# A change to a kernel

A Trainium2 kernel in raw Bass. Each change is traced through the code before it is run; then its result is given, and at the end why.

## The inputs

From the reference program:

~~~python
kernel_name = 'mk_vit_tower_d1_tok_img1024_r4_1e1252'
~~~

The reference program's inputs, by name, type and shape:

~~~text
x: float32 [8, 3, 256, 256]
L0_tok_scharr: float32 [2, 1, 3, 3]
L0_attn_norm1_w: float32 [256]
L0_attn_norm1_b: float32 [256]
L0_attn_norm2_w: float32 [256]
L0_attn_norm2_b: float32 [256]
L0_attn_wq: float32 [256, 256]
L0_attn_wk: float32 [256, 256]
L0_attn_wv: float32 [256, 256]
L0_attn_wo: float32 [256, 256]
L0_attn_w1: float32 [1024, 256]
L0_attn_b1: float32 [1024]
L0_attn_w2: float32 [256, 1024]
L0_attn_b2: float32 [256]
L0_attn_ls1: float32 [256]
L0_attn_ls2: float32 [256]
L0_ffn_gate_w: float32 [16, 256]
L0_ffn_w1: float32 [16, 128, 256]
L0_ffn_w3: float32 [16, 128, 256]
L0_ffn_w2: float32 [16, 256, 128]
L0_ffn_sw1: float32 [128, 256]
L0_ffn_sw3: float32 [128, 256]
L0_ffn_sw2: float32 [256, 128]
~~~

## The kernel

This version passes the check below. Parts that the changes do not touch are left out, as marked.

~~~python
from contextlib import ExitStack
import numpy as np
import concourse.bass as bass
from concourse import mybir
F32 = mybir.dt.float32
F32R = mybir.dt.float32r
I32 = mybir.dt.int32
BF16 = mybir.dt.bfloat16
ALU = mybir.AluOpType
ACT = mybir.ActivationFunctionType
AX = mybir.AxisListType
P = 128
NIMG, NCH, D = 8, 3, 256
T = 256
NT = T // P
# ... lines 16 to 22 stand in the diff
EXPERTS, HID, TOPK = 16, 128, 4
BLK = 512
NBLK = NIMG * T // BLK
BT = BLK // P
GRAY = (0.2989, 0.587, 0.114)
EPS = 1e-5
ROOT_BITS = float(0x5F3759DF)
MASKED = -1e30
# ... lines 31 to 40 stand in the diff
w1_high w1_low w2_high w2_low ffn1_done gelu_done hidden_high hidden_low ffn2_done ffn_bias ffn_scaled h3_ready stats3 mv3 vars3 root3 xf_ready
xfT_done xfT_copied xfT_low gate_high gate_low gate_done gate_max gate_shift gate_exp top_ready keys_set keys_ready replaced picked
sum_ready inv_ready combine_ready we_high we_low moe_h_done silu_done prod_ready hid_high hid_low moe_out_done acc_ready out_stored
""".split()
def build(nc, x, shift, scharr_rows, scharr, ident, ident16, mask0, mask1, rope_cos_t, rope_sin_t,
          wqkT, wvT, woT, ls1_rows, n1w, n1b, n2w, n2b, w1T, b1, w2T, b2_rows, ls2_rows,
          gateT, e13T, e2T, out):
    with ExitStack() as ctx:
        def sb(name, shape, dt=F32, until=ctx):
            return until.enter_context(nc.sbuf_tensor(name, shape, dt))
        def ps(name, shape):
            return ctx.enter_context(nc.psum_tensor(name, shape, F32))
        sem = {n: ctx.enter_context(nc.semaphore(n)) for n in STAGES}
        idf = sb("idf", [P, P])
# ... lines 55 to 68 stand in the diff
        b2 = sb("b2", [P, D])
        norm_wb = sb("norm_wb", [P, 4, KC])
        w1 = sb("w1", [P, KC, FFN])
        b1c = sb("b1c", [P, FC])
        w2 = sb("w2", [P, FC, D])
        gate = sb("gate", [P, KC, EXPERTS])
# ... lines 75 to 82 stand in the diff
        root3 = sb("root3", [P, 3, 1, TILES])
        with ExitStack() as phase:
            xin = sb("xin", [P, 2, NCH, NT, D], until=phase)
            gray = sb("gray", [P, 2, NT, D + 2], until=phase)
            halo = sb("halo", [3, 2, NT, D], until=phase)
            edge = sb("edge", [P, 2, NT, D], until=phase)
            xhat = sb("xhat", [P, NT, D], until=phase)
# ... lines 90 to 99 stand in the diff
            rinv = sb("rinv", [P, NG, NT, 4], until=phase)
            AO = sb("AO", [P, 2, NT, D], until=phase)
            aoT = sb("aoT", [P, KC, T], until=phase)
            wos = sb("wos", [P, NT, D], until=phase)
            xhat2 = sb("xhat2", [P, NT, D], until=phase)
            h2 = sb("h2", [P, KC, T], until=phase)
            stats = sb("stats", [P, 2, NT, 6], until=phase)
            mv = sb("mv", [P, 2, NT, 2], until=phase)
            vars1 = sb("vars1", [P, 2, NT], until=phase)
# ... lines 109 to 114 stand in the diff
            w2high = sb("w2high", [P, FC, D], F32R, phase)
            w2low = sb("w2low", [P, FC, D], F32R, phase)
            G = sb("G", [P, 2, FC, BLK], F32R, phase)
            Glow = sb("Glow", [P, 2, FC, BLK], F32R, phase)
            gelu = sb("gelu", [P, 2, BLK], until=phase)
            fb = sb("fb", [P, 2, 2, D], until=phase)
            fs = sb("fs", [P, 2, 2, D], until=phase)
# ... lines 122 to 128 left out
        keys = sb("keys", [P, TILES, 8])
# ... lines 130 to 143 left out
        S, TP, O, Fb = bank[0:3], bank[3:5], bank[5], bank[6:8]
        Ov = O[:, 0:NT * 4 * (HD + 1)].rearrange("p (t h d) -> p t h d", t=NT, h=4)
        def w(eng, signal, value):
            if not (isinstance(value, int) and value <= 0):
                eng.wait_ge(signal, value)
# ... lines 149 to 160 left out
        def at(n, count):
            return slice(n, n + count) if isinstance(n, int) else bass.ds(n, count)
        xv = x.rearrange("i c (t p) d -> p i c t d", p=P)
        ov = out.rearrange("i (t p) d -> p (i t) d", p=P)
        x_loaded = (sem["x_loaded0"], sem["x_loaded1"])
        halo_loaded = (sem["halo_loaded0"], sem["halo_loaded1"])
        w_loaded = (sem["w_loaded0"], sem["w_loaded1"])
        Y = [bank[4], bank[5]]
# ... lines 169 to 171 left out
        CREDIT_XFT, CREDIT_HIDDEN, CREDIT_HID, CREDIT_LOW = 2, 2, 2, 1
        block = ctx.enter_context(nc.Block())
        @block.sync
        def _(sp):
# ... lines 176 to 187 left out
            for dst, src in filters:
                sp.dma_start(dst, src).then_inc(sem["filter_loaded"], 16)
            sp.wait_ge(sem["memset_done"], 1)
            for t in range(NT):
                dy, col = (2, P - 1) if t == 0 else (0, 0)
                for f in range(2):
                    sp.dma_start(halo_band[:, f, t, col:col + 1],
                                 scharr[f, 0, dy:dy + 1, :].rearrange("a d -> d a")
                                 ).then_inc(sem["halo_band_loaded"], 16)
            for dst, src in first_constants:
                sp.dma_start(dst, src).then_inc(sem["const_a"], 16)
            load_x(1, 1)
            load_halo(0, 0)
            for dst, src in later_constants:
                sp.dma_start(dst, src).then_inc(sem["const_b"], 16)
            def load_expert(e, u):
# ... lines 204 to 216 stand in the diff
            load_expert(EXPERTS, 0)
            for b in range(NBLK):
                sp.wait_ge(sem["acc_ready"], CREDIT_ACC + BT * (NBLK * EXPERTS + b + 1))
                sp.dma_start(ov[:, BT * b:BT * b + BT], Hb[:, BT * b:BT * b + BT]).then_inc(sem["out_stored"], 16)
            sp.wait_ge(sem["out_stored"], 16 * NBLK)
# ... lines 222 to 227 stand in the diff
            def make_gray(i, u):
                w(pool, sem["conv_done"], 2 * (i - 1))
                wait_apart(pool, x_loaded[u], 8 * NCH * (i - u) + 16 * NCH, sem["pool_carrier"])
                g = gray[:, u, :, 1:D + 1]
                for c in range(NCH):
                    pool.tensor_scalar(xin[:, u, c], xin[:, u, c], GRAY[c], None, ALU.mult).then_inc(sem["gray_part"], 1)
                pool.wait_ge(sem["gray_part"], 4 * i + 3)
                pool.tensor_tensor(g, xin[:, u, 0], xin[:, u, 1], ALU.add).then_inc(sem["gray_part"], 1)
                pool.wait_ge(sem["gray_part"], 4 * i + 4)
# ... lines 237 to 251 stand in the diff
                pool.tensor_tensor(XTlow[:, :, at_l], h2[:], XT[:, :, at_l].bitcast(F32), ALU.subtract
                                   ).then_inc(sem["h2T_low"], 1)
            def step(i, u, front, tail, gray_next):
# ... lines 255 to 273 stand in the diff
                step(2 * j + 2, 0, True, True, True)
            step(NIMG - 3, 1, True, True, True)
# ... lines 276 to 286 stand in the diff
                for u in range(2):
                    for f in range(FC):
                        pool.wait_ge(sem["hidden_high"], FC * (2 * j + u) + f + 1)
                        pool.tensor_tensor(Glow[:, u, f], gelu[:, f % 2], G[:, u, f].bitcast(F32), ALU.subtract
                                           ).then_inc(sem["hidden_low"], 1)
            def weights_low(e, u, part):
                pool.wait_ge(sem["we_high"], 2 * e + part + 1)
                whole, high, low = ((w13, w13high, w13low), (we2, we2high, we2low))[part]
# ... lines 295 to 302 left out
            pool.sem_inc(sem["hid_low"], CREDIT_HID)
# ... lines 304 to 312 left out
        def _(pe):
            def in_parts(pe, dst, factors, first=True, last=True):
                factors = [(tuple(a), tuple(b)) for a, b in factors]
                steps = ([(a[0], y) for a, b in factors for y in b] + [(a[1], b[0]) for a, b in factors])
                for n, (left, right) in enumerate(steps):
                    mm = pe.matmul(dst, left, right, start=(first and n == 0), stop=(last and n == len(steps) - 1))
# ... lines 319 to 326 stand in the diff
                    for t in range(NT):
                        mm = pe.matmul(Fb[f][:, t * D:t * D + D], halo_band[:, f, t],
                                       halo[:, v, t],
                                       start=False, stop=(t == NT - 1))
                    mm.then_inc(sem["conv_done"], 1)
            def turn(dst, src):
                for c in range(KC):
                    for t in range(NT):
                        mm = pe.transpose(dst[:, c * T + t * P:c * T + t * P + P], src[:, t, c * P:c * P + P], idf[:])
                return mm
            def project(dst, src, weights):
                for t in range(NT):
                    for c in range(KC):
                        mm = pe.matmul(dst[:, t * D:t * D + D], src[:, c, t * P:t * P + P], weights[:, c],
                                       start=(c == 0), stop=(c == KC - 1))
                return mm
            def norm_turn(m):
                pe.wait_ge(sem["xhat_ready"], NT * (m + 1))
                w(pe, sem["aoT_copied"], m - 1)
                turn(Fb[0], xhat).then_inc(sem["xT_done"], 1)
            def project_qk(m, t):
                if t == 0:
                    pe.wait_ge(sem["hT_ready"], KC * (m + 1))
                    w(pe, sem["wo_scaled"], m - 1)
                for c in range(KC):
                    mm = pe.matmul(Fb[1 - t][:], hT[:, c, t * P:t * P + P], wqk[:, c],
                                   start=(c == 0), stop=(c == KC - 1))
                mm.then_inc(sem["qk_done"], 1)
            def project_v(m):
# ... lines 356 to 375 stand in the diff
                if front:
                    pe.wait_ge(sem["abs_ready"], 2 * (l + 3))
                else:
                    pe.wait_ge(sem["h2_ready"], KC * l)
                turn(Fb[0], AO[:, v]).then_inc(sem["aoT_done"], 1)
            def project_out(l):
                pe.wait_ge(sem["aoT_copied"], l + 1)
                project(Fb[1], aoT, wo).then_inc(sem["wo_done"], 1)
            def norm2_turn(l, front):
                pe.wait_ge(sem["xhat2_ready"], NT * (l + 1))
                if front:
                    pe.wait_ge(sem["rope_terms"], 6 * (l + 3))
                turn(Fb[0], xhat2).then_inc(sem["x2T_done"], 1)
# ... lines 389 to 406 stand in the diff
                w(pe, sem["pT_copied"], UNITS * i + n - 1)
# ... lines 408 to 413 stand in the diff
                if k == 0:
                    w(pe, sem["ao_ready"], NG * i + g)
# ... lines 416 to 427 stand in the diff
                scores(i, u, 0)
                scores(i, u, 1)
                for n in range(UNITS):
                    if n + 2 < UNITS:
                        scores(i, u, n + 2)
                    if front and n == 0:
# ... lines 434 to 438 left out
                    if front and n == 3:
                        norm_turn(i + 1)
                    if front and n == 4:
                        project_qk(i + 1, 0)
                        project_qk(i + 1, 1)
                    if front and n == 5:
                        project_v(i + 1)
# ... lines 446 to 452 stand in the diff
                attend(i, u, UNITS - 1)
            pe.wait_ge(sem["const_a"], 16 * len(first_constants))
            pe.wait_ge(sem["band_ready"], 6)
            pe.wait_ge(sem["halo_band_loaded"], 16 * 4)
            conv(0, 0)
            norm_turn(0)
# ... lines 459 to 465 stand in the diff
            with pe.Fori(0, (NIMG - 2) // 2) as j:
                step(2 * j + 1, 1, True, True)
                step(2 * j + 2, 0, True, True)
            step(NIMG - 1, 1, False, True)
            heads_out(NIMG - 1, 1, False)
            project_out(NIMG - 1)
            norm2_turn(NIMG - 1, False)
            def ffn(b, u):
                for f in range(FC):
                    pe.wait_ge(sem["gelu_done"], CREDIT_GELU + FC * b + f - 3)
                    mm = in_parts(pe, bank[f % 4][:], (
                        ((part[:, c, f * P:f * P + P] for part in (w1high, w1low)),
                         (part[:, c, at(b * BLK, BLK)] for part in (XT, XTlow))) for c in range(KC)))
                    mm.then_inc(sem["ffn1_done"], 1)
                for half in range(2):
                    pe.wait_ge(sem["ffn_bias"], CREDIT_BIAS + 2 * b + half - 1)
                    for f in range(FC):
                        if half == 0:
                            pe.wait_ge(sem["hidden_low"], CREDIT_HIDDEN + FC * b + f + 1)
                        for t in range(2):
                            k = (2 * half + t) * P
                            mm = in_parts(pe, Y[half][:, t * D:t * D + D], [
# ... lines 488 to 490 left out
                    mm.then_inc(sem["ffn2_done"], 1)
            pe.sem_inc(sem["ffn2_done"], CREDIT_FFN2)
            pe.wait_ge(sem["h2T_low"], CREDIT_LOW + NIMG)
# ... lines 494 to 506 left out
            for k in range(TILES):
                mm = in_parts(pe, gate_bank[:, k * EXPERTS:k * EXPERTS + EXPERTS], (
# ... lines 509 to 511 left out
            def moe_hidden(n, q, e):
# ... lines 513 to 516 left out
                for which in range(2):
                    mm = in_parts(pe, bank[2 * which + q % 2][:], (
# ... lines 519 to 521 left out
            def moe_out(n, q, e):
# ... lines 523 to 525 left out
                for half in range(2):
                    pe.wait_ge(sem["acc_ready"], CREDIT_ACC + BT * (n - 2) + 2 * half + 2)
                    for t in range(2):
                        k = (2 * half + t) * P
                        mm = in_parts(pe, bank[4 + 2 * (q % 2) + half][:, t * D:t * D + D], [
                            ((part[:, q % 2, k:k + P] for part in (hidhigh, hidlow)),
                             (part[:, q // NBLK] for part in (we2high, we2low)))])
                    mm.then_inc(sem["moe_out_done"], 1)
            pe.sem_inc(sem["moe_out_done"], CREDIT_OUT)
# ... lines 535 to 544 left out
        def _(act):
# ... lines 546 to 551 left out
            def norm_copy(m):
                act.wait_ge(sem["xT_done"], m + 1)
                w(act, sem["v_done"], m)
                for c in range(KC):
                    act.activation(hT[:, c], Fb[0][:, c * T:c * T + T], ACT.Identity,
                                   scale=norm_wb[:, 0, c:c + 1], bias=norm_wb[:, 1, c:c + 1]).then_inc(sem["hT_ready"], 1)
            def v_copy(m, v):
                act.wait_ge(sem["v_done"], m + 1)
# ... lines 560 to 569 stand in the diff
                act.activation(aoT[:], Fb[0][:].rearrange("p (c k) -> p c k", c=KC), ACT.Identity
                               ).then_inc(sem["aoT_copied"], 1)
            def norm2_copy(l):
                act.wait_ge(sem["x2T_done"], l + 1)
                act.wait_ge(sem["h2T_low"], CREDIT_LOW + l)
                for c in range(KC):
                    act.activation(h2[:, c], Fb[0][:, c * T:c * T + T], ACT.Identity,
                                   scale=norm_wb[:, 2, c:c + 1], bias=norm_wb[:, 3, c:c + 1]).then_inc(sem["h2_ready"], 1)
                act.wait_ge(sem["h2_ready"], KC * (l + 1))
                act.activation(XT[:, :, at(l * T, T)], h2[:], ACT.Identity).then_inc(sem["h2T_ready"], 1)
            def exps(i, u, n):
                k = n % 3
                heads, keys = (4, P) if k == 0 else (2, 2 * P)
# ... lines 583 to 588 left out
            def step(i, u, front, tail):
                for n in range(UNITS):
                    exps(i, u, n)
                    if front and n == 0:
# ... lines 593 to 595 left out
                    if front and n == 3:
                        norm_copy(i + 1)
                    if front and n == 5:
# ... lines 599 to 613 stand in the diff
                step(2 * j + 1, 1, True, True)
                step(2 * j + 2, 0, True, True)
            act.wait_ge(sem["conv_done"], 2 * NIMG)
            act.wait_ge(sem["h_ready"], NIMG)
            act.wait_ge(sem["v_done"], NIMG)
            act.wait_ge(sem["rope_ready"], NT * NIMG)
            act.activation(w1high[:], w1[:], ACT.Identity).then_inc(sem["w1_high"], 1)
            act.activation(w2high[:], w2[:], ACT.Identity).then_inc(sem["w2_high"], 1)
# ... lines 622 to 624 left out
            act.wait_ge(sem["h2T_low"], CREDIT_LOW + NIMG)
            act.sem_inc(sem["gelu_done"], CREDIT_GELU)
            with act.Fori(0, NBLK // 2) as j:
                for u in range(2):
                    b = 2 * j + u
                    act.wait_ge(sem["ffn2_done"], CREDIT_FFN2 + 2 * (b - 1))
                    for f in range(FC):
# ... lines 632 to 636 left out
                        act.activation(G[:, u, f], gelu[:, f % 2], ACT.Identity).then_inc(sem["hidden_high"], 1)
            def weights_high(e, u):
                act.wait_ge(w_loaded[u], 16 * (e - u) + 32)
                act.wait_ge(sem["moe_out_done"], CREDIT_OUT + 2 * NBLK * (e - 1))
                act.activation(w13high[:, u], w13[:, u], ACT.Identity).then_inc(sem["we_high"], 1)
                act.activation(we2high[:, u], we2[:, u], ACT.Identity).then_inc(sem["we_high"], 1)
            act.wait_ge(sem["xf_ready"], 1)
            act.activation(gatehigh[:], gate[:], ACT.Identity).then_inc(sem["gate_high"], 1)
            act.activation(w13high[:, 0], w13[:, 0], ACT.Identity).then_inc(sem["we_high"], 1)
            act.activation(we2high[:, 0], we2[:, 0], ACT.Identity).then_inc(sem["we_high"], 1)
            with act.Fori(0, NIMG // 2) as j:
                for u in range(2):
                    k = 2 * j + u
                    act.wait_ge(sem["xfT_done"], k + 1)
                    act.activation(XT[:, :, at(k * T, T)], bank[u][:].rearrange("p (c k) -> p c k", c=KC),
                                   ACT.Identity).then_inc(sem["xfT_copied"], 1)
            act.wait_ge(sem["gate_shift"], 1)
            act.activation(gexp[:, :, 0:EXPERTS], gsh[:], ACT.Exp).then_inc(sem["gate_exp"], 1)
            def gated(n, q):
# ... lines 656 to 660 left out
                act.activation(hidhigh[:, q % 2], hid[:, q % 2], ACT.Identity).then_inc(sem["hid_high"], 1)
# ... lines 662 to 670 left out
        def _(dve):
            def norm_stats(k, m, src, counted, found):
                for t in range(NT):
                    dve.bn_stats(stats[:, k, t], src(t)).then_inc(counted, 1)
                wait_apart(dve, counted, NT * (m + 1), sem["dve_carrier"])
                for t in range(NT):
                    dve.bn_aggr(mv[:, k, t], stats[:, k, t]).then_inc(found, 1)
            def inverse_root(v, r, m, done):
# ... lines 679 to 681 left out
                for it in range(3):
# ... lines 683 to 686 left out
                    dve.tensor_tensor(b, a, y, ALU.mult).then_inc(done, 1)
# ... lines 688 to 691 left out
            def tile_of(buf, m):
                return lambda t: buf[:, at(NT * m + t, 1)].rearrange("p a d -> p (a d)")
            def edge_sum(m):
                dve.wait_ge(sem["abs_ready"], 2 * (m + 1))
                dve.tensor_tensor(Hb[:, at(NT * m, NT)], edge[:, 0], edge[:, 1], ALU.add).then_inc(sem["h_ready"], 1)
                wait_apart(dve, sem["h_ready"], m + 1, sem["dve_carrier"])
                norm_stats(0, m, tile_of(Hb, m), sem["stats1"], sem["mv1"])
            def first_norms(m):
                v = mv[:, 0, :, 1]
                dve.wait_ge(sem["mv1"], NT * (m + 1))
                dve.tensor_scalar(vars1[:, 0], v, EPS, None, ALU.add).then_inc(sem["vars1"], 1)
                dve.tensor_scalar(vars1[:, 1], v, 1.0 + EPS, EPS * EPS, ALU.mult, ALU.add
# ... lines 704 to 713 stand in the diff
                                      root1[:, 0, 1, t:t + 1], ALU.subtract, ALU.mult).then_inc(sem["xhat_ready"], 1)
            def rope(m, t):
                dve.wait_ge(sem["qk_done"], NT * m + t + 1)
                w(dve, sem["rope_ready"], NT * (m - 1) + t + 1)
                qk = Fb[1 - t][:].rearrange("p (a h d) -> p a h d", a=2, h=HEADS)
                half = HD // 2
                cos = cosT[:, t].unsqueeze(2).broadcast_to([P, 2, HEADS, HD])
                sin = sinT[:, t].unsqueeze(2).broadcast_to([P, 2, HEADS, HD])
                dve.tensor_tensor(rcos[:, t], qk, cos, ALU.mult).then_inc(sem["rope_terms"], 1)
                dve.tensor_tensor(rsin[:, t, :, :, 0:half], qk[:, :, :, half:HD], sin[:, :, :, 0:half], ALU.mult
                                  ).then_inc(sem["rope_terms"], 1)
# ... lines 725 to 733 stand in the diff
                dve.tensor_tensor(wos[:], Fb[1][:].rearrange("p (t d) -> p t d", t=NT),
# ... lines 735 to 748 stand in the diff
                heads = 4 if k == 0 else 2
                dve.wait_ge(sem["scores_done"], UNITS * i + n + 1)
                dve.tensor_reduce(negmax[:, u, n, 0:heads], S[k][:].rearrange("p (h k) -> p h k", h=heads),
                                  AX.X, ALU.max, negate=True).then_inc(sem["negmax_ready"], 1)
            def pT_copy(i, n):
                dve.wait_ge(sem["pT_done"], UNITS * i + n + 1)
                w(dve, sem["pv_done"], UNITS * i + n - 2)
                dve.tensor_copy(pT[:, n % 3], TP[n % 2][:].rearrange("p (q k) -> p q k", q=4)).then_inc(sem["pT_copied"], 1)
            def divide(i, u, g):
# ... lines 758 to 764 stand in the diff
                row_max(i, u, 0)
                row_max(i, u, 1)
                for n in range(UNITS):
                    if n + 2 < UNITS:
                        row_max(i, u, n + 2)
                    if front and n == 0:
# ... lines 771 to 773 left out
                    if front and n == 2:
# ... lines 775 to 778 left out
                        second_stats(i - 1)
                    if front and n in (4, 5):
# ... lines 781 to 788 stand in the diff
                divide(i, u, NG - 1)
            dve.wait_ge(sem["filter_loaded"], 16 * len(filters))
            for dy in range(3):
                if dy:
                    dve.wait_ge(sem["band_part"], 6 * dy)
                for f in range(2):
                    for dx in range(3):
# ... lines 796 to 798 left out
                        if dy == 0:
                            dve.tensor_scalar(o, shf[:, dy], tap, None, ALU.mult).then_inc(done, 1)
                        else:
                            dve.scalar_tensor_tensor(out=o, in0=shf[:, dy], scalar=tap, in1=o,
                                                     op0=ALU.mult, op1=ALU.add).then_inc(done, 1)
# ... lines 804 to 814 stand in the diff
                step(2 * j + 1, 1, True, True)
                step(2 * j + 2, 0, True, True)
            step(NIMG - 1, 1, False, True)
            scale_out(NIMG - 1)
# ... lines 819 to 825 stand in the diff
                    dve.wait_ge(sem["ffn2_done"], CREDIT_FFN2 + r + 1)
                    y = fb[:, q % 2]
                    dve.tensor_tensor(y, Y[q % 2][:].rearrange("p (t d) -> p t d", t=2),
                                      b2[:].unsqueeze(1).broadcast_to([P, 2, D]), ALU.add).then_inc(sem["ffn_bias"], 1)
                    dve.wait_ge(sem["ffn_bias"], CREDIT_BIAS + r + 1)
                    dve.tensor_tensor(fs[:, q % 2], y, ls2[:].unsqueeze(1).broadcast_to([P, 2, D]),
                                      ALU.mult).then_inc(sem["ffn_scaled"], 1)
                    dve.wait_ge(sem["ffn_scaled"], r + 1)
                    h = Hb[:, at(2 * r, 2)]
                    dve.tensor_tensor(h, h, fs[:, q % 2], ALU.add).then_inc(sem["h3_ready"], 1)
                    wait_apart(dve, sem["h3_ready"], r + 1, sem["dve_carrier"])
                    for t in range(2):
                        dve.bn_stats(stats3[:, at(2 * r + t, 1)].rearrange("p a d -> p (a d)"),
                                     tile_of(Hb, r)(t)).then_inc(sem["stats3"], 1)
            dve.wait_ge(sem["stats3"], TILES)
            for k in range(TILES):
                dve.bn_aggr(mv3[:, k], stats3[:, k]).then_inc(sem["mv3"], 1)
            dve.wait_ge(sem["mv3"], TILES)
            dve.tensor_scalar(vars3[:, 0], mv3[:, :, 1], EPS, None, ALU.add).then_inc(sem["vars3"], 1)
            dve.wait_ge(sem["vars3"], 1)
            inverse_root(vars3[:], root3, 0, sem["root3"])
            dve.sem_inc(sem["xfT_low"], CREDIT_XFT)
            def low_part(k):
                dve.wait_ge(sem["xfT_copied"], k + 1)
                tokens = slice(k * T, k * T + T)
                dve.tensor_tensor(XTlow[:, :, tokens], bank[k % 2][:].rearrange("p (c k) -> p c k", c=KC),
                                  XT[:, :, tokens].bitcast(F32), ALU.subtract).then_inc(sem["xfT_low"], 1)
# ... lines 853 to 971 left out
~~~

## The check

Each version is built for the chip and then run in the instruction-level simulator with its race detector on. The run must end, and the outputs must be finite and agree with the reference within bounds. A version can fail by a data race, a semaphore race, a deadlock, NaN or inf, wrong values, a read of memory that it has not written, or a refusal by the build. The simulator fills memory that was never written with NaN and refuses most reads of bytes that still belong to an earlier tile. The race detector takes semaphore waits and drains, with what follows from them, as order. Queue order serves between TensorE's matmuls and transposes, except in the row-tile case below; on another engine it does not order a compute instruction's write after an earlier compute instruction's read, whatever the distance. It also counts as data races, when nothing orders them, two engines on one PSUM bank and 32-partition quadrant, reads included; two matmuls from different row tiles of one tiling mode into one bank and quadrant; and two Pool instructions in which different Q7 cores both read or both write the same 16 partitions, the cores being counted from each operand's start partition. A wait on an engine's compute instruction covers its earlier compute instructions. Most reads of SBUF or PSUM bytes last written under another tensor's name are refused, padding included.

## Change 1, to the kernel above

~~~diff
--- before.py
+++ after.py
@@ -16,7 +16,9 @@
 KC = D // P
 TILES = NIMG * NT
 HEADS, HD = 16, 16
-PAD = 32
+PARTS = 4
+PAIRS = HEADS // 2
+ROWS = PARTS * HD
 WINDOW = 125
 FFN = 1024
 FC = FFN // P
@@ -31,10 +33,10 @@
 NG = 4
 UNITS = 3 * NG
 STAGES = """
-x_loaded0 x_loaded1 halo_loaded0 halo_loaded1 halo_band_loaded filter_loaded const_a const_b w_loaded0 w_loaded1 memset_done pool_carrier dve_carrier pad_zero
+x_loaded0 x_loaded1 halo_loaded0 halo_loaded1 halo_band_loaded filter_loaded const_a const_b w_loaded0 w_loaded1 memset_done pool_carrier dve_carrier ones_set
 gray_part gray_ready band_part band_ready conv_done abs_ready h_ready
 stats1 mv1 vars1 root1 x1_ready xhat_ready
-xT_done hT_ready qk_done v_done rope_terms rope_ready v_ready qkT_done qkT_act qkT_dve
+xT_done hT_ready qk_done v_done rope_terms rope_ready rope_high rope_low v_ready qkT_done qkT_act qkT_dve
 scores_done negmax_ready exp_done pT_done pT_copied pv_done recip_ready ao_ready
 aoT_done aoT_copied wo_done wo_scaled x2_ready base_ready
 stats2 mv2 vars2 root2 xhat2_ready x2T_done h2_ready h2T_ready h2T_low
@@ -55,14 +57,6 @@
         idb = sb("idb", [P, P], BF16)
         msk0 = sb("msk0", [P, P], BF16)
         msk1 = sb("msk1", [P, 2 * P], BF16)
-        cosT = sb("cosT", [P, NT, 2, HD])
-        sinT = sb("sinT", [P, NT, 2, HD])
-        shf = sb("shf", [P, 3, P])
-        schr = sb("schr", [P, 18])
-        band = sb("band", [P, 2, 3, P])
-        halo_band = sb("halo_band", [3, 2, NT, P])
-        wqk = sb("wqk", [P, KC, 2 * D])
-        wv = sb("wv", [P, KC, D])
         wo = sb("wo", [P, KC, D])
         ls1 = sb("ls1", [P, D])
         ls2 = sb("ls2", [P, D])
@@ -75,8 +69,6 @@
         Hb = sb("Hb", [P, TILES, D])
         XT = sb("XT", [P, KC, NIMG * T], F32R)
         XTlow = sb("XTlow", [P, KC, NIMG * T], F32R)
-        w13 = sb("w13", [P, 2, KC, 2 * HID])
-        we2 = sb("we2", [P, 2, D])
         stats3 = sb("stats3", [P, TILES, 6])
         mv3 = sb("mv3", [P, TILES, 2])
         vars3 = sb("vars3", [P, 1, TILES])
@@ -90,10 +82,20 @@
             hT = sb("hT", [P, KC, T], until=phase)
             rcos = sb("rcos", [P, 2, 2, HEADS, HD], until=phase)
             rsin = sb("rsin", [P, 2, 2, HEADS, HD], until=phase)
-            X1 = sb("X1", [P, TILES, D], until=phase)
-            qkp = sb("qkp", [P, NT, 2, HEADS, PAD], until=phase)
+            cosT = sb("cosT", [P, NT, 2, HD], until=phase)
+            sinT = sb("sinT", [P, NT, 2, HD], until=phase)
+            shf = sb("shf", [P, 3, P], until=phase)
+            schr = sb("schr", [P, 18], until=phase)
+            band = sb("band", [P, 2, 3, P], until=phase)
+            halo_band = sb("halo_band", [3, 2, NT, P], until=phase)
+            wqk = sb("wqk", [P, KC, 2 * D], until=phase)
+            wv = sb("wv", [P, KC, D], until=phase)
+            x1 = sb("x1", [P, 2, NT, D], until=phase)
+            x2 = sb("x2", [P, NT, D], until=phase)
+            qkr = sb("qkr", [P, NT, 2, HEADS, HD], until=phase)
+            qks = sb("qks", [P, NT, 2, HEADS, PARTS, HD], F32R, phase)
             V = sb("V", [P, 2, NT, HEADS, HD + 1], until=phase)
-            QKT = sb("QKT", [P, 2, 2, NG, T], until=phase)
+            QKT = sb("QKT", [P, 2, 2, PAIRS, T], F32R, phase)
             negmax = sb("negmax", [P, 2, UNITS, 4], until=phase)
             prob = sb("prob", [P, 2, 512], until=phase)
             pT = sb("pT", [P, 3, 4, P], until=phase)
@@ -109,6 +111,8 @@
             vars2 = sb("vars2", [P, 1, NT], until=phase)
             root1 = sb("root1", [P, 3, 2, NT], until=phase)
             root2 = sb("root2", [P, 3, 1, NT], until=phase)
+        w13 = sb("w13", [P, 2, KC, 2 * HID])
+        we2 = sb("we2", [P, 2, D])
         with ExitStack() as phase:
             w1high = sb("w1high", [P, KC, FFN], F32R, phase)
             w1low = sb("w1low", [P, KC, FFN], F32R, phase)
@@ -204,13 +208,13 @@
                 w(sp, sem["we_low"], 2 * (e - 1))
                 sp.dma_start(w13[:, u], e13T[:, at(e, 1)].rearrange("p e c h -> p (e c) h")).then_inc(w_loaded[u], 16)
                 sp.dma_start(we2[:, u], e2T[:, at(e, 1)].rearrange("p e d -> p (e d)")).then_inc(w_loaded[u], 16)
-            load_expert(0, 0)
-            load_expert(1, 1)
             load_halo(1, 1)
             with sp.Fori(1, NIMG // 2) as j:
                 for u in range(2):
                     load_x(2 * j + u, u)
                     load_halo(2 * j + u, u)
+            load_expert(0, 0)
+            load_expert(1, 1)
             with sp.Fori(1, EXPERTS // 2) as j:
                 for u in range(2):
                     load_expert(2 * j + u, u)
@@ -222,6 +226,7 @@
         @block.gpsimd
         def _(pool):
             pool.sem_inc(sem["h2T_low"], CREDIT_LOW)
+            pool.sem_inc(sem["base_ready"], CREDIT_LOW)
             pool.memset(halo_band[:], 0.0).then_inc(sem["memset_done"], 1)
             pool.memset(gray[:], 0.0).then_inc(sem["memset_done"], 1)
             pool.wait_ge(sem["memset_done"], 2)
@@ -237,15 +242,20 @@
                 pool.tensor_tensor(g, g, xin[:, u, 2], ALU.add).then_inc(sem["gray_ready"], 1)
             def rope_add(m, t):
                 pool.wait_ge(sem["rope_terms"], 3 * (NT * m + t + 1))
-                w(pool, sem["qkT_done"], 4 * m)
-                pool.tensor_tensor(qkp[:, t, :, :, 0:HD], rcos[:, t], rsin[:, t], ALU.add).then_inc(sem["rope_ready"], 1)
-            def residual(l):
+                w(pool, sem["rope_low"], 4 * (m - 1) + 2 * t + 2)
+                pool.tensor_tensor(qkr[:, t], rcos[:, t], rsin[:, t], ALU.add).then_inc(sem["rope_ready"], 1)
+            def rope_low(m, t):
+                for qk, (high, low) in enumerate(((slice(0, 4, 2), slice(1, 4, 2)), (slice(0, 2), slice(2, 4)))):
+                    pool.wait_ge(sem["rope_high"], 4 * m + 2 * t + qk + 1)
+                    pool.tensor_tensor(qks[:, t, qk, :, low], qkr[:, t, qk].unsqueeze(2).broadcast_to([P, HEADS, 2, HD]),
+                                       qks[:, t, qk, :, high].bitcast(F32), ALU.subtract).then_inc(sem["rope_low"], 1)
+            def residual(l, u):
                 pool.wait_ge(sem["wo_scaled"], l + 1)
-                x1 = X1[:, at(NT * l, NT)]
-                pool.tensor_tensor(x1, wos[:], x1, ALU.add).then_inc(sem["x2_ready"], 1)
+                pool.wait_ge(sem["base_ready"], CREDIT_LOW + l)
+                pool.tensor_tensor(x2[:], wos[:], x1[:, u], ALU.add).then_inc(sem["x2_ready"], 1)
                 pool.wait_ge(sem["x2_ready"], l + 1)
                 h = Hb[:, at(NT * l, NT)]
-                pool.tensor_tensor(h, h, x1, ALU.add).then_inc(sem["base_ready"], 1)
+                pool.tensor_tensor(h, h, x2[:], ALU.add).then_inc(sem["base_ready"], 1)
             def h2_low(l):
                 pool.wait_ge(sem["h2T_ready"], l + 1)
                 at_l = at(l * T, T)
@@ -255,19 +265,21 @@
                 if gray_next:
                     make_gray(i + 2, u)
                 if tail:
-                    residual(i - 1)
+                    residual(i - 1, 1 - u)
                 if front:
                     for t in range(NT):
                         rope_add(i + 1, t)
+                    for t in range(NT):
+                        rope_low(i + 1, t)
                 if tail:
                     h2_low(i - 1)
             make_gray(0, 0)
-            pool.memset(qkp[:], 0.0).then_inc(sem["pad_zero"], 1)
-            pool.memset(V[:], 1.0).then_inc(sem["pad_zero"], 1)
+            pool.memset(V[:], 1.0).then_inc(sem["ones_set"], 1)
             make_gray(1, 1)
-            pool.wait_ge(sem["pad_zero"], 2)
             for t in range(NT):
                 rope_add(0, t)
+            for t in range(NT):
+                rope_low(0, t)
             step(0, 0, True, False, True)
             with pool.Fori(0, (NIMG - 4) // 2) as j:
                 step(2 * j + 1, 1, True, True, True)
@@ -276,11 +288,11 @@
             step(NIMG - 2, 0, True, True, False)
             pool.wait_ge(sem["w1_high"], 1)
             pool.tensor_tensor(w1low[:], w1[:], w1high[:].bitcast(F32), ALU.subtract).then_inc(sem["w1_low"], 1)
-            residual(NIMG - 2)
+            residual(NIMG - 2, 0)
             pool.wait_ge(sem["w2_high"], 1)
             pool.tensor_tensor(w2low[:], w2[:], w2high[:].bitcast(F32), ALU.subtract).then_inc(sem["w2_low"], 1)
             h2_low(NIMG - 2)
-            residual(NIMG - 1)
+            residual(NIMG - 1, 1)
             h2_low(NIMG - 1)
             pool.sem_inc(sem["hidden_low"], CREDIT_HIDDEN)
             with pool.Fori(0, NBLK // 2) as j:
@@ -319,8 +331,8 @@
                 return mm
             def conv(m, v):
                 pe.wait_ge(halo_loaded[v], 8 * NT * (m - v) + 16 * NT)
-                w(pe, sem["qkT_act"], 2 * m)
-                w(pe, sem["qkT_dve"], 2 * m)
+                w(pe, sem["qkT_act"], 4 * m)
+                w(pe, sem["qkT_dve"], 4 * m)
                 for f in range(2):
                     for dx in range(3):
                         pe.matmul(Fb[f][:], band[:, f, dx], gray[:, v, :, dx:dx + D], start=(dx == 0), stop=False)
@@ -356,20 +368,19 @@
                 pe.wait_ge(sem["rope_terms"], 6 * m + 3)
                 project(Fb[1], hT, wv).then_inc(sem["v_done"], 1)
             def turn_qk(m, n):
-                t, qk = n // 2, n % 2
-                pe.wait_ge(sem["rope_ready"], NT * m + t + 1)
+                t, qk, half = n // 4, n // 2 % 2, n % 2
+                pe.wait_ge(sem["rope_low"], 4 * m + 2 * t + qk + 1)
                 if n == 0:
                     pe.wait_ge(sem["v_ready"], m + 1)
                 if n == 1:
                     pe.wait_ge(sem["rope_terms"], 6 * m + 6)
                     w(pe, sem["h2_ready"], KC * (m - 1))
-                if n == 2:
-                    pe.wait_ge(sem["qkT_act"], 2 * m + 1)
-                if n == 3:
-                    pe.wait_ge(sem["qkT_dve"], 2 * m + 1)
-                for g in range(NG):
-                    mm = pe.transpose(Fb[1 - n % 2][:, g * P:g * P + P],
-                                      qkp[:, t, qk, 4 * g:4 * g + 4].rearrange("p h d -> p (h d)"), idf[:])
+                if n >= 2:
+                    pe.wait_ge(sem["qkT_dve"] if half else sem["qkT_act"], 4 * m + n // 2)
+                for j in range(4):
+                    heads = slice(8 * half + 2 * j, 8 * half + 2 * j + 2)
+                    mm = pe.transpose(Fb[1 - half][:, j * P:j * P + P],
+                                      qks[:, t, qk, heads].rearrange("p h a d -> p (h a d)").bitcast(F32), idf[:])
                 mm.then_inc(sem["qkT_done"], 1)
             def heads_out(l, v, front):
                 pe.wait_ge(sem["ao_ready"], NG * (l + 1))
@@ -389,18 +400,19 @@
             def scores(i, u, n):
                 g, k = n // 3, n % 3
                 if n == 0:
-                    pe.wait_ge(sem["qkT_act"], 2 * (i + 1))
-                    pe.wait_ge(sem["qkT_dve"], 2 * (i + 1))
+                    pe.wait_ge(sem["qkT_act"], 4 * (i + 1))
+                    pe.wait_ge(sem["qkT_dve"], 4 * (i + 1))
                 w(pe, sem["exp_done"], UNITS * i + n - 2)
                 heads = range(4) if k == 0 else range(2 * k - 2, 2 * k)
                 keys = P if k == 0 else 2 * P
                 m = (msk0 if k == 0 else msk1)[:].unsqueeze(1).broadcast_to([P, len(heads), keys])
                 pe.matmul(S[k][:].rearrange("p (h k) -> p h k", k=keys), idb[:], m, start=True, stop=False)
-                r = slice(PAD * g, PAD * g + PAD)
+                r = slice(ROWS * (g % 2), ROWS * (g % 2) + ROWS)
                 for slot, j in enumerate(heads):
+                    pair = 4 * (g // 2) + j
                     mm = pe.matmul(S[k][:, slot * keys:slot * keys + keys],
-                                   QKT[r, u, 0, j, 0:P] if k == 0 else QKT[r, u, 0, j, P:T],
-                                   QKT[r, u, 1, j, 0:keys], start=False, stop=(slot == len(heads) - 1))
+                                   QKT[r, u, 0, pair, 0:P] if k == 0 else QKT[r, u, 0, pair, P:T],
+                                   QKT[r, u, 1, pair, 0:keys], start=False, stop=(slot == len(heads) - 1))
                 mm.then_inc(sem["scores_done"], 1)
             def turn_probs(i, n):
                 pe.wait_ge(sem["exp_done"], UNITS * i + n + 1)
@@ -408,6 +420,8 @@
                 for q in range(4):
                     mm = pe.transpose(TP[n % 2][:, q * P:q * P + P], prob[:, n % 2, q * P:q * P + P], idf[:])
                 mm.then_inc(sem["pT_done"], 1)
+            def head(g, j):
+                return 8 * (g // 2) + 2 * j + g % 2
             def attend(i, u, n):
                 g, k = n // 3, n % 3
                 pe.wait_ge(sem["pT_copied"], UNITS * i + n + 1)
@@ -416,12 +430,12 @@
                     if n == 0:
                         pe.wait_ge(sem["v_ready"], i + 1)
                     for j in range(4):
-                        mm = pe.matmul(Ov[:, 0, j], pT[:, n % 3, j], V[:, u, 0, 4 * j + g], start=True, stop=True)
+                        mm = pe.matmul(Ov[:, 0, j], pT[:, n % 3, j], V[:, u, 0, head(g, j)], start=True, stop=True)
                 else:
                     for slot in range(2):
                         j = 2 * k - 2 + slot
                         for t in range(NT):
-                            mm = pe.matmul(Ov[:, 1, j], pT[:, n % 3, 2 * slot + t], V[:, u, t, 4 * j + g],
+                            mm = pe.matmul(Ov[:, 1, j], pT[:, n % 3, 2 * slot + t], V[:, u, t, head(g, j)],
                                            start=(t == 0), stop=(t == NT - 1))
                 mm.then_inc(sem["pv_done"], 1)
             def step(i, u, front, tail):
@@ -446,7 +460,8 @@
                     if tail and n == 7:
                         norm2_turn(i - 1, front)
                     if front and n >= 8:
-                        turn_qk(i + 1, n - 8)
+                        turn_qk(i + 1, 2 * (n - 8))
+                        turn_qk(i + 1, 2 * (n - 8) + 1)
                     turn_probs(i, n)
                     if n >= 1:
                         attend(i, u, n - 1)
@@ -459,7 +474,7 @@
             project_qk(0, 0)
             project_qk(0, 1)
             project_v(0)
-            for n in range(4):
+            for n in range(8):
                 turn_qk(0, n)
             pe.wait_ge(sem["const_b"], 16 * len(later_constants))
             step(0, 0, True, False)
@@ -560,10 +575,16 @@
                 w(act, sem["pv_done"], UNITS * (m - 1))
                 act.activation(V[:, v, :, :, 0:HD], Fb[1][:].rearrange("p (t h d) -> p t h d", t=NT, h=HEADS),
                                ACT.Identity).then_inc(sem["v_ready"], 1)
+            def rope_high(m, t):
+                act.wait_ge(sem["rope_ready"], NT * m + t + 1)
+                w(act, sem["qkT_done"], 8 * m)
+                for qk, high in enumerate((slice(0, 4, 2), slice(0, 2))):
+                    act.activation(qks[:, t, qk, :, high], qkr[:, t, qk].unsqueeze(2).broadcast_to([P, HEADS, 2, HD]),
+                                   ACT.Identity).then_inc(sem["rope_high"], 1)
             def qkT_copy(m, v, n):
-                t = n // 2
-                act.wait_ge(sem["qkT_done"], 4 * m + n + 1)
-                act.activation(QKT[:, v, 0, :, t * P:t * P + P], Fb[1][:].rearrange("p (g k) -> p g k", g=NG),
+                t, qk = n // 4, n // 2 % 2
+                act.wait_ge(sem["qkT_done"], 8 * m + n + 1)
+                act.activation(QKT[:, v, qk, 0:4, t * P:t * P + P], Fb[1][:].rearrange("p (j k) -> p j k", j=4),
                                ACT.Identity).then_inc(sem["qkT_act"], 1)
             def ao_copy(l):
                 act.wait_ge(sem["aoT_done"], l + 1)
@@ -599,15 +620,19 @@
                         v_copy(i + 1, 1 - u)
                     if tail and n == 7:
                         norm2_copy(i - 1)
-                    if front and n in (8, 10):
-                        qkT_copy(i + 1, 1 - u, n - 8)
+                    if front and n in (6, 7):
+                        rope_high(i + 1, n - 6)
+                    if front and n >= 8:
+                        qkT_copy(i + 1, 1 - u, 2 * (n - 8))
             act.wait_ge(sem["const_a"], 16 * len(first_constants))
             edges(0)
             norm_copy(0)
-            act.wait_ge(sem["pad_zero"], 2)
+            act.wait_ge(sem["ones_set"], 1)
             v_copy(0, 0)
-            qkT_copy(0, 0, 0)
-            qkT_copy(0, 0, 2)
+            for t in range(NT):
+                rope_high(0, t)
+            for n in range(0, 8, 2):
+                qkT_copy(0, 0, n)
             act.wait_ge(sem["const_b"], 16 * len(later_constants))
             step(0, 0, True, False)
             with act.Fori(0, (NIMG - 2) // 2) as j:
@@ -704,10 +729,12 @@
                                   ).then_inc(sem["vars1"], 1)
                 dve.wait_ge(sem["vars1"], 2 * (m + 1))
                 inverse_root(vars1[:], root1, m, sem["root1"])
+            def normalize_tokens(m, v):
+                w(dve, sem["x2_ready"], m - 1)
+                for t in range(NT):
+                    dve.tensor_scalar(x1[:, v, t], tile_of(Hb, m)(t), mv[:, 0, t, 0:1],
+                                      root1[:, 0, 0, t:t + 1], ALU.subtract, ALU.mult).then_inc(sem["x1_ready"], 1)
             def normalize_first(m):
-                for t in range(NT):
-                    dve.tensor_scalar(tile_of(X1, m)(t), tile_of(Hb, m)(t), mv[:, 0, t, 0:1],
-                                      root1[:, 0, 0, t:t + 1], ALU.subtract, ALU.mult).then_inc(sem["x1_ready"], 1)
                 w(dve, sem["xT_done"], m)
                 for t in range(NT):
                     dve.tensor_scalar(xhat[:, t], tile_of(Hb, m)(t), mv[:, 0, t, 0:1],
@@ -725,9 +752,9 @@
                 dve.tensor_tensor(rsin[:, t, :, :, half:HD], qk[:, :, :, 0:half], sin[:, :, :, half:HD], ALU.mult
                                   ).then_inc(sem["rope_terms"], 1)
             def qkT_copy(m, v, n):
-                t = n // 2
-                dve.wait_ge(sem["qkT_done"], 4 * m + n + 1)
-                dve.tensor_copy(QKT[:, v, 1, :, t * P:t * P + P], Fb[0][:].rearrange("p (g k) -> p g k", g=NG)
+                t, qk = n // 4, n // 2 % 2
+                dve.wait_ge(sem["qkT_done"], 8 * m + n + 1)
+                dve.tensor_copy(QKT[:, v, qk, 4:8, t * P:t * P + P], Fb[0][:].rearrange("p (j k) -> p j k", j=4)
                                 ).then_inc(sem["qkT_dve"], 1)
             def scale_out(l):
                 dve.wait_ge(sem["wo_done"], l + 1)
@@ -735,14 +762,14 @@
                                   ls1[:].unsqueeze(1).broadcast_to([P, NT, D]), ALU.mult).then_inc(sem["wo_scaled"], 1)
             def second_stats(l):
                 wait_apart(dve, sem["x2_ready"], l + 1, sem["dve_carrier"])
-                norm_stats(1, l, tile_of(X1, l), sem["stats2"], sem["mv2"])
+                norm_stats(1, l, lambda t: x2[:, t], sem["stats2"], sem["mv2"])
             def second_norm(l):
                 dve.wait_ge(sem["mv2"], NT * (l + 1))
                 dve.tensor_scalar(vars2[:, 0], mv[:, 1, :, 1], EPS, None, ALU.add).then_inc(sem["vars2"], 1)
                 dve.wait_ge(sem["vars2"], l + 1)
                 inverse_root(vars2[:], root2, l, sem["root2"])
                 for t in range(NT):
-                    dve.tensor_scalar(xhat2[:, t], tile_of(X1, l)(t), mv[:, 1, t, 0:1], root2[:, 0, 0, t:t + 1],
+                    dve.tensor_scalar(xhat2[:, t], x2[:, t], mv[:, 1, t, 0:1], root2[:, 0, 0, t:t + 1],
                                       ALU.subtract, ALU.mult).then_inc(sem["xhat2_ready"], 1)
             def row_max(i, u, n):
                 k = n % 3
@@ -758,7 +785,7 @@
                 dve.wait_ge(sem["pv_done"], UNITS * i + 3 * (g + 1))
                 dve.reciprocal(rinv[:, g], Ov[:, :, :, HD]).then_inc(sem["recip_ready"], 1)
                 dve.wait_ge(sem["recip_ready"], NG * i + g + 1)
-                ao = AO[:, u].rearrange("p t (h g d) -> p t h g d", g=NG, d=HD)[:, :, :, g]
+                ao = AO[:, u].rearrange("p t (a j b d) -> p t a j b d", a=2, j=4, d=HD)[:, :, g // 2, :, g % 2]
                 dve.tensor_tensor(ao, Ov[:, :, :, 0:HD], rinv[:, g].unsqueeze(3).broadcast_to([P, NT, 4, HD]),
                                   ALU.mult).then_inc(sem["ao_ready"], 1)
             def step(i, u, front, tail):
@@ -781,8 +808,10 @@
                         rope(i + 1, n - 4)
                     if tail and n == 6:
                         second_norm(i - 1)
-                    if front and n in (9, 11):
-                        qkT_copy(i + 1, 1 - u, n - 8)
+                    if front and n == 6:
+                        normalize_tokens(i + 1, 1 - u)
+                    if front and n >= 8:
+                        qkT_copy(i + 1, 1 - u, 2 * (n - 8) + 1)
                     pT_copy(i, n)
                     if n % 3 == 0 and n:
                         divide(i, u, n // 3 - 1)
@@ -804,11 +833,12 @@
             edge_sum(0)
             first_norms(0)
             normalize_first(0)
+            normalize_tokens(0, 0)
             dve.wait_ge(sem["const_a"], 16 * len(first_constants))
             rope(0, 0)
             rope(0, 1)
-            qkT_copy(0, 0, 1)
-            qkT_copy(0, 0, 3)
+            for n in range(1, 8, 2):
+                qkT_copy(0, 0, n)
             dve.wait_ge(sem["const_b"], 16 * len(later_constants))
             step(0, 0, True, False)
             with dve.Fori(0, (NIMG - 2) // 2) as j:
@@ -819,7 +849,7 @@
             second_stats(NIMG - 1)
             second_norm(NIMG - 1)
             dve.sem_inc(sem["ffn_bias"], CREDIT_BIAS)
-            dve.wait_ge(sem["base_ready"], NIMG)
+            dve.wait_ge(sem["base_ready"], CREDIT_LOW + NIMG)
             with dve.Fori(0, NBLK // 2) as j:
                 for q in range(4):
                     r = 4 * j + q
~~~

### Trace

1. The diff in order.
- Constants: PAD goes. PARTS=4, PAIRS=8 and ROWS=64 come.
- STAGES: pad_zero becomes ones_set. rope_high and rope_low are new.
- Space: cosT, sinT, shf, schr, band, halo_band, wqk and wv move into the first phase. w13 and we2 move behind it. X1 becomes x1 (two slots) plus x2, qkp becomes qkr and qks, and QKT becomes F32R with 8 pairs.
- SP: load_expert(0,0) and (1,1) go behind the image loop.
- Pool: credit on base_ready; rope_add, rope_low, residual; the qkp memset goes.
- PE: conv counts, turn_qk in 8 parts over Fb, K=64 scores, head(g,j).
- ACT: rope_high, and qkT_copy at n=8..11.
- DVE: normalize_tokens, qkT_copy, x2 statistics, AO view, and base_ready with its credit.

2. Space. Persistent bytes:
- idf to msk1: 1536
- wo, ls1, ls2, b2: 5120
- norm_wb, w1, b1c, w2, gate: 32+8192+32+8192+128 = 16576
- Hb, XT, XTlow: 49152
- stats3, mv3, vars3, root3: 768

The sum is 73152. First phase, running offsets: xin 12288, gray 16416, halo 20512, edge 24608, xhat 26656, hT 28704, rcos 32800, rsin 36896, cosT/sinT 37408, shf 38944, schr (padded) 39040, band 42112, halo_band 44160, wqk 48256, wv 50304, x1 54400, x2 56448, qkr 60544, qks 76928, V 81280, QKT 114048, negmax 114432, prob 118528, pT 124672, rinv 124800, AO 128896, aoT/wos/xhat2/h2 137088, small ones 137376. The total is 210528. The Trainium skill (SBUF) gives 224 less 16 KiB, which is about 208 KiB. It fits with about 2300 to spare.

3. Do the expert loads hit live bytes? w13 (4096) and we2 (2048) take offsets 0..6144, exactly xin[:, 0]. For e=0 and e=1, `w(sp, sem["we_low"], 2 * (e - 1))` gives -2 and 0, so no wait. The last user of xin[:, 0] is make_gray(6). SP issues load_halo(7,1) just before. Its body is left out. However, halo has 3 rows that meet the three dx taps of halo_band and carries gray values, which exist only in gray, made by Pool. A halo load of image 7 therefore has to follow gray_ready 8, which covers image 6's reads of xin. This rests on the shape of halo, not on a printed wait; it is the least visible place.

4. Expert reads. `act.activation(w13high[:, 0], w13[:, 0]` has no printed w_loaded wait near it; lines 622 to 624 are left out. The DMA count per slot is unchanged (32), so any such wait keeps its meaning, and SP reaches the loads without needing ACT's later work.

5. FFN buffers over the new layout, base 6144. w1high ends at 14336 (xin, gray), w1low at 22528 (gray, halo, edge), w2high at 30720 (edge, xhat, hT, rcos), w2low at 38912 (rcos, rsin, cosT, sinT, shf). ACT waits conv_done 16, h_ready 8, v_done 8 and rope_ready 16 first. The cos/sin reads feed rope_terms, thus rope_ready. G onward (38912 to 116736) covers the end of shf, schr, band, halo_band, wqk, wv, x1, x2, qkr, qks, V, QKT, negmax and part of prob, and starts after h2T_low 1+8, the end of the tower.

6. Rope split. rope_add(m,t) waits rope_low 4(m-1)+2t+2. m=1,t=0 needs 2, meaning both parts of (0,0) are done, and those had waited for ACT's reads of qkr. m=0 gives -2 and 0. rope_high waits rope_ready 2m+t+1 and qkT_done 8m, so PE has finished qks of image m-1. rope_low waits rope_high 4m+2t+qk+1, which also orders its read of Pool's own qkr. q high goes to parts 0,2 and low to 1,3; k high to 0,1 and low to 2,3. The products are hh, lh, hl, ll, the full product. All four parts are written, so no byte of qks stays NaN.

7. turn_qk. n=0..7: t=n//4, qk=n//2%2, half=n%2, bank Fb[1-half]. n=0 waits v_ready (Fb[1]); n=1 waits rope_terms 6m+6 and h2_ready 2(m-1) (Fb[0]). n=2 waits qkT_act 4m+1, n=3 qkT_dve 4m+1, n=7 qkT_dve 4m+3: each the copy of n-2. ACT copies even n to pairs 0:4, DVE odd n to 4:8. Conv's 4m and scores' 4(i+1) match four copies each per image.

8. Head mapping. Transpose rows are 64h+16a+d, so rows 64(g%2) of pair 4(g//2)+j hold head 8(g//2)+2j+g%2. That is head(g,j), and the AO view (a j b d) gives the same number. For g=3, j=2 all three say 13.

9. Row tiles. Rows 0-63 and 64-127 use S[k] for g and g+1. Does something separate them? `w(pe, sem["exp_done"], UNITS * i + n - 2)` demands exp of unit n-3, the same bank. The mask matmul uses all 128 rows, another mode. K=64 at partitions 0 or 64 fits the 32-row groups. QKT is written only as F32R, by ACT and DVE.

10. Cycle check, step i, m=i+1. DVE n=4,5 ropes; Pool adds; ACT n=6 does rope_high(0), n=7 norm2_copy(i-1) then rope_high(1). norm2_copy needs PE n=7, which needs DVE second_norm at n=6 and h2T_low 1+(i-1), from the previous Pool step. PE n=8 needs rope_low 4m+1, from ACT n=6. PE n=9 needs the copies of n=8, which both engines issue after work on unit 8 that PE already fed: row_max(10) needs scores(10), issued before the turns. PE n=10 needs rope_low 4m+3, from ACT n=7. PE n=11 needs the copies at n=10; exps(10) needs at most turn_probs(8). No cycle.

11. x1 and x2. normalize_tokens(m) writes slot m%2 after x2_ready m-1, so residual(m-2) has read it. Its mv and root1 still belong to image m, since edge_sum and first_norms replace them only in the next step. residual(i-1,1-u), residual(6,0) and residual(7,1) pick the right slots. x2 is rewritten after wo_scaled l+1; scale_out(l) comes behind second_norm(l-1) on DVE, and the wait covers that. Pool's own second add is covered by base_ready 1+l, with l=0 met by the credit. DVE's final wait is 1+8.

12. V and ones. One memset gives ones_set 1; ACT waits 1 before v_copy(0,0), and PE follows through v_ready. No printed wait on pad_zero remains.

13. Operands. rope_low and rope_high use three free dims [16,2,16], a stride-0 input and SBUF only, so Pool touches no PSUM. The transposes read qks as F32 with an F32 identity.

14. Weighing. No printed line yields a fault. The riskiest new access is the expert DMA into former xin bytes, closed by load_halo(7,1) needing the gray of image 7; next come the spare bytes, about 2300. The forecast is that this version passes.

Verdict before the run: it passes the check (chance of passing: 82 in 100).

### Result

The version failed with a data race.

~~~text
RaceCondition: Single-core race (core 0)
READ(w13) without proper synchronization with prior op WRITE(w13) that updates w_loaded0 to 16, but this READ only waited on w_loaded0 >= 0. The prior op is SDMA packets on HWDGE queue of SP (qSPDynamicHW) engines 0,1,2,3,4,5,6,7,8,9,10,11,12,13,14,15 (#66 on engine 0).
Prior Instruction I-144 :  SP DMACopy out=[dt.float32@w13_set:[[1024, 128], [1, 512]]] in=[dt.float32@in_e13T_set:[[8704, 128], [1, 512]]] queue=qSPDynamicHW mode=Copy oob_is_err=True cce_op=AluOpType.bypass single_packet=False ant_dge_precooked=True  update:S[w_loaded0]+=16
Current Instruction I-3590 : ACT Activation out=[dt.float32r@w13high_set:[[1024, 128], [1, 512]]] in=[dt.float32@w13_set:[[1024, 128], [1, 512]], 0, 1, 0] func=ActivationFunctionType.Identity  update:S[we_high]++1
Prior Instruction Traceback:
  File 
~~~

## Trying a fix

The message sets I-3590, ACT's copy of `w13[:, 0]` into `w13high[:, 0]`, against I-144, SP's load of `w13`, which brings w_loaded0 to 16; the reader had waited for 0. The traceback is cut. ACT waits only `xf_ready` there; `weights_high`, which holds a wait on `w_loaded[u]`, is not used for expert 0. Formerly `load_expert(0, 0)` preceded the image loads on SP's queue. By the Trainium skill (DMA), a semaphore increment lands after earlier writes of its engine, so waits on those later loads likely covered the weights. Moving the call behind the loop removed that cover; step 4 dismissed the missing wait. A repair must wait for both loads, 16 + 16 = 32. Before the `w13` copy one wait also covers `we2`, and Pool through `we_high`. Moving the loads back would hit live `xin`. Expert 1 already waits 32.

~~~diff
--- before.py
+++ after.py
@@ -668,4 +668,5 @@
             act.wait_ge(sem["xf_ready"], 1)
             act.activation(gatehigh[:], gate[:], ACT.Identity).then_inc(sem["gate_high"], 1)
+            act.wait_ge(w_loaded[0], 32)
             act.activation(w13high[:, 0], w13[:, 0], ACT.Identity).then_inc(sem["we_high"], 1)
             act.activation(we2high[:, 0], we2[:, 0], ACT.Identity).then_inc(sem["we_high"], 1)
~~~

Only expert 0's two loads can bring w_loaded0 to 32, since expert 2's load waits `we_low` 2, which follows these ACT copies. So the count is exact and no later increment races with it. SP issues both loads without waiting for late ACT work, so no cycle arises. Space is unchanged. What remains is a fault in the left-out expert code that this race hid; the tower and FFN came before the message. Chance of passing: 88 in 100.

The patched version passed the check.

The run confirms that the missing wait was the whole fault: the race is gone and nothing was hidden behind it; the patched version was not run on a chip. The patch cures the fault, keeps the late loads and gives up no part of the change. "preceded the image loads" is too wide: images 0 and 1 were loaded earlier, and `load_halo(1, 1)` and the loop from image 2 came after. What covered the weights before remains a guess about left-out bodies. That `weights_high` is not used for expert 0, and that `we_low` 2 follows both ACT copies, also rests on left-out lines: the calls of `weights_high` and the end of `weights_low` are not printed.

## Why change 1 failed

The deciding rule comes from the message and the Trainium skill (DMA): only the full completion count shows that data has landed. Before the change, completions of later image loads, waited for on the way to ACT, very likely stood in for it. Behind the loop, no printed wait takes in a later completion before these reads.

On a chip the order is equally missing, but the whole FFN phase lies between load and read, so a stale read there is unlikely and was not run.

The trace in hindsight. Step 4 went wrong. It stood on the exact read, said it "has no printed w_loaded wait near it", and then went on with "any such wait keeps its meaning", assuming that a wait existed. It never asked what ordered the pair before the move.

The wait in `weights_high` shows what a reader of these weights needs, and the two direct copies for slot 0 have nothing like it. Step 3 checked the move only for the overwrite of `xin`, the write's beginning, and not for its completion.

Step 14 ranks the `xin` reuse as riskiest and takes the missing printed wait for no fault; its forecast is therefore wrong. The byte sums of steps 2 and 5 recount correctly, and the patched version passes with that layout.

To carry over. When a DMA is moved later on its queue, check that each reader comes after a wait on that DMA's own semaphore at the full count, on its own engine or on another whose work it waits for. If there is none, find which later DMA's completion used to cover it, and whether one still comes before the read.
